# A change to a kernel

A Trainium2 kernel in raw Bass. Each change is traced through the code before it is run; then its result is given, and at the end why.

## The inputs

From the reference program:

~~~python
kernel_name = 'mk_adaln_d1_jaxref_r4_555c22'
~~~

The reference program's inputs, by name, type and shape:

~~~text
L0_attn_x: float32 [4, 512, 512]
L0_attn_Wq: float32 [512, 2048]
L0_attn_bq: float32 [2048]
L0_attn_Wk: float32 [512, 2048]
L0_attn_bk: float32 [2048]
L0_attn_Wv: float32 [512, 2048]
L0_attn_bv: float32 [2048]
L0_attn_Wo: float32 [2048, 512]
L0_attn_bo: float32 [512]
L0_ffn_gate_weight: float32 [8, 512]
L0_ffn_w_gate: float32 [8, 352, 512]
L0_ffn_w_up: float32 [8, 352, 512]
L0_ffn_w_down: float32 [8, 512, 352]
L0_ffn_sw_gate: float32 [704, 512]
L0_ffn_sw_up: float32 [704, 512]
L0_ffn_sw_down: float32 [512, 704]
L0_c: float32 [4, 512]
L0_wmod: float32 [512, 3072]
~~~

## The kernel

This version passes the check below. Parts that the changes do not touch are left out, as marked.

~~~python
from contextlib import ExitStack
import numpy as np
import concourse.bass as bass
from concourse import mybir
F32 = mybir.dt.float32
F32R = mybir.dt.float32r
I32 = mybir.dt.int32
U32 = mybir.dt.uint32
ALU = mybir.AluOpType
ACT = mybir.ActivationFunctionType
AX_X = mybir.AxisListType.X
P = 128
D = 512
DC = D // P
B = 4
T = 512
TT = T // P
NT = B * TT
N = B * T
H = 16
HP = H // 2
# ... lines 22 to 24 left out
E = 8
F = 352
FC = 3
FK = [P, P, F - 2 * P]
NX = E + 2
WG, WU, WD = 0, DC * F, 2 * DC * F
WE = 2 * DC * F + FC * D
# ... lines 32 to 59 left out
PT_AT = [0, T, 2 * T]
PT_BANKS = [4, 5, 0]
S_PARTS = [(0, 1), (2,), (3,)]
# ... lines 63 to 65 left out
PT_LEN = [T, T, 2 * P]
# ... lines 67 to 74 left out
    [("plain", 0), ("plain", 1), 0, ("plain", 2), ("plain", 3)]
    + [v for v in range(1, NV) if UNITS[HALVES[v][0]][0] == "q"])}
# ... lines 77 to 87 stand in the diff
G_SUM, W_SUM, U_SUM, C22, C11, C12, C21 = 1, 2, 3, 4, 5, 6, 7
def sum_count(v, what):
# ... lines 90 to 112 left out
def coefficients():
    e, t, j = np.arange(E), np.arange(NT), np.arange(NSLOT)
    rows = {
# ... lines 116 to 128 left out
def adaln_layer(nc, x, wq, bq, wk, bk, wv, bv, wo, bo, gate_t, wexp, c_t, wmod, ident_in, causal_in,
                tri_in, coef_in, out):
    ctx = ExitStack()
    with ctx:
        def sem(name):
            return ctx.enter_context(nc.semaphore(name))
        def sbuf(scope, name, shape, dt=F32):
            return scope.enter_context(nc.sbuf_tensor(name, shape, dt))
# ... lines 137 to 139 left out
        q_d = dram("q_transposed", (B, H, P, T))
        k_d = dram("keys", (NIT, P, 2, 2, T))
        h_d = dram("h_parts", (2, 2, P, 2, T))
# ... lines 143 to 146 left out
        bank = [ctx.enter_context(nc.psum_tensor(f"bank{i}", [P, T], F32)) for i in range(8)]
        ident = sbuf(ctx, "ident", [P, P])
        causal = sbuf(ctx, "causal", [P, P])
        bq_c = sbuf(ctx, "bq_c", [P, H])
        bk_c = sbuf(ctx, "bk_c", [P, H])
        bv_c = sbuf(ctx, "bv_c", [P, H])
        modc = sbuf(ctx, "modc", [P, 2, DC, B])
        bo_b = sbuf(ctx, "bo_b", [P, D])
        acc = sbuf(ctx, "acc", [P, NT, D])
        mh = sbuf(ctx, "minus_half", [P, TT])
        stat = sbuf(ctx, "stat", [P, TT, 6])
        mv = sbuf(ctx, "mean_var", [P, TT, 2])
        ve = sbuf(ctx, "var_eps", [P, TT])
        rs0 = sbuf(ctx, "rstd_seed", [P, TT])
# ... lines 161 to 166 stand in the diff
            return acc_cols[:, at:at + width].rearrange(f"p ({dims}) -> p {dims}", **sizes)
        stage = [chunks(s * DC * D, "c n", c=DC, n=D) for s in range(3)]
        x_in = chunks(3 * DC * D, "i n", i=TT, n=D)
        w_x = chunks(3 * DC * D, "c n", c=DC, n=D)
        raw = [chunks(k * DC * 2 * P, "c n", c=DC, n=2 * P) for k in range(2)]
        s_raw = chunks(DC * D, "s c n", s=4, c=2, n=P)
        ct = [acc_cols[:, at:at + T] for at in (DC * D + 2 * T, DC * D + 3 * T)]
        e1_s, g_s, w_s, u_s = (acc_cols[:, 2 * DC * D + k * T:2 * DC * D + (k + 1) * T] for k in range(4))
        s12 = ExitStack()
        h_hi = sbuf(s12, "h_hi", [P, B * DC, T], F32R)
        h_lo = sbuf(s12, "h_lo", [P, B * DC, T], F32R)
        s1 = ExitStack()
# ... lines 179 to 181 left out
        t_both = [sbuf(s1, "t_parts0", [P, 12, T], F32R)]
# ... lines 183 to 185 left out
        t_both.append(sbuf(s1, "t_parts1", [P, 12, T], F32R))
        u_hi, u_lo = [], []
        for k in range(2):
            u_hi.append(sbuf(s1, f"unit_hi{k}", [P, 4 * D], F32R))
            u_lo.append(sbuf(s1, f"unit_lo{k}", [P, 4 * D], F32R))
        s1k = ExitStack()
# ... lines 192 to 212 stand in the diff
                return (h_hi, h_lo)[which][:, (2 * k + 1) * DC:(2 * k + 1) * DC + 2, :]
            at = 6 * which + {3: 0, 4: 2, 2: 4}[j]
# ... lines 215 to 226 left out
        k_even = sbuf(s2, "k_even", [P, 2, 2, T], F32R)
        q_hi = sbuf(s2, "q_hi", [P, 2, T], F32R)
        q_lo = sbuf(s2, "q_lo", [P, 2, T], F32R)
        k_odd = sbuf(s2, "k_odd", [P, 2, 2, T], F32R)
# ... lines 231 to 305 left out
        modw_ld = {0: sem("modw_ld0"), 1: sem("modw_ld1"), 3: sem("modw_ld_later"), 2: sem("modw_ld2")}
        modw_ld[4] = modw_ld[5] = modw_ld[3]
# ... lines 308 to 314 left out
        mod_full = sem("mod_full")
        mod_ev = sem("mod_ev")
        mod_st = sem("mod_st")
        modt_full = sem("modt_full")
        modc_ok = sem("modc_ok")
# ... lines 320 to 334 left out
        t_ok = sem("t_ok")
# ... lines 336 to 339 left out
        q_ev = sem("q_ev")
# ... lines 341 to 354 left out
        acc_ok = sem("acc_ok")
# ... lines 356 to 364 left out
        s_exp = sem("s_exp")
# ... lines 366 to 429 left out
        def wait_apart(eng, *waits):
            waits = [(s, v if isinstance(v, int) else eng.to_reg(v)) for s, v in waits]
            eng.wait_ge(c_ld, 16)
            for s, v in waits:
                eng.wait_ge(s, v)
# ... lines 435 to 440 left out
        def walk_steps(eng, step):
            step(0, 0, True, False)
            with eng.Fori(0, HP - 1) as p:
# ... lines 444 to 458 left out
        k_v = k_d.rearrange("n p k h t -> p n (k h t)")
        def stage1_over(eng):
# ... lines 461 to 467 stand in the diff
        def finished(i):
            return f_ok, i + 1
        @block.sync
        def _(sp):
            sp.dma_start(c_in[:, :, :], c_t.rearrange("(c p) b -> p c b", p=P)).then_inc(c_ld, 16)
            def mod_weights(m, to):
                sp.dma_start(to, wmod_v[:, :, m * D:(m + 1) * D]).then_inc(modw_ld[m], 16)
# ... lines 475 to 478 left out
            mod_weights(0, stage[0])
            for t in range(TT):
                sp.dma_start(x_in[:, t, :], x_t[:, t, :]).then_inc(x0_ld[t], 16)
            mod_weights(1, stage[1])
# ... lines 483 to 488 left out
            mod_weights(3, mod_early[:, 0])
            mod_weights(2, mod_early[:, 1])
            sp.dma_start(xs[1], x_t[:, TT:2 * TT, :]).then_inc(x_ld[0], 16)
            sp.wait_ge(mod_full, 1)
            raw_weights(0)
# ... lines 494 to 503 stand in the diff
                for which, part in enumerate((h_hi, h_lo)):
# ... lines 505 to 508 left out
            def plain(b):
                for j in range(4):
                    sp.wait_ge(q_ev, b * 4 + j + 1)
# ... lines 512 to 514 left out
                if b == 1:
                    store_mod(3)
            def half(v):
                i, s = HALVES[v]
                kind, pair = UNITS[i]
                if v in RAW:
# ... lines 521 to 532 stand in the diff
                                              ((half_ok, sum_count(v, C11)), b0, 0, 0),
# ... lines 534 to 537 left out
                else:
                    kv = K_NO[v]
                    for k, (done, count, b, h) in enumerate(((k22_ok, kv + 1, b1, 1), (kl_ok, 3 * kv + 1, b0, 0),
                                                             (kl_ok, 3 * kv + 2, b1, 0), (kl_ok, 3 * kv + 3, b0, 1))):
                        e = ring_slot(4 * kv + k)
                        sp.wait_ge(done, count)
# ... lines 544 to 549 stand in the diff
                    sp.wait_ge(w_full, 7 * (NV - 2))
# ... lines 551 to 595 left out
            def load_shared(k, at, end):
                src = slice(E * WE + at, E * WE + end)
                for w, wx_d in ((w_hi, wx_hi_d), (w_lo, wx_lo_d)):
                    if k == 0:
                        sp.dma_start(w[:, 0:WUA].bitcast(F32).rearrange("p (c n) -> p c n", c=DC)[:, :, 0:F],
                                     wx_d[:, src].rearrange("p (c n) -> p c n", c=DC)).then_inc(we_ld[k], 16)
                    else:
                        to = slice(at + DC * E, end + DC * E)
                        sp.dma_start(w[:, to].bitcast(F32), wx_d[:, src]).then_inc(we_ld[k], 16)
            def step(p, b, first, last):
                n = p * B + b
                tail = b - 1 if isinstance(p, int) and p == HP - 1 else -1
                if tail == 2:
# ... lines 609 to 620 left out
                if b == 1 and count:
# ... lines 622 to 627 stand in the diff
                        load_xr(tail)
# ... lines 629 to 643 left out
                if not last and tail != 1:
                    sp.wait_ge(q_ok, n * 2 + 4)
# ... lines 646 to 651 stand in the diff
                    sp.wait_ge(h2_st, 16)
                    load_xin(0)
                    load_xr(tail)
                    sp.wait_ge(v_full, NIT * 2)
                    for k in range(2):
# ... lines 657 to 671 stand in the diff
            def load_w(e, s):
# ... lines 673 to 730 left out
            for i, t in enumerate(GATHER):
                sp.wait_ge(*finished(i))
                sp.dma_start(out_t[:, t, :], acc[:, t, :]).then_inc(out_st, 16)
            sp.wait_ge(out_st, 16 * NT)
        @block.gpsimd
        def _(pool):
# ... lines 737 to 741 left out
            def sums(i):
                w, k = raw[i % 2], 4 * i
                pool.wait_ge(raw_ld[i % 2], 16 * (i // 2 + 1))
                pool.wait_ge(*((ul_ok, 2 * i) if i else (mod_full, 2)))
                w11, w12, w21, w22 = (w[:, c:c + 2, h * P:(h + 1) * P] for h in range(2) for c in (0, 2))
                pool.tensor_tensor(s_raw[:, 0], w21, w22, ALU.add).then_inc(sum_ok, 1)
                pool.tensor_tensor(s_raw[:, 2], w11, w21, ALU.subtract).then_inc(sum_ok, 1)
                pool.wait_ge(sum_ok, k + 1)
                pool.tensor_tensor(s_raw[:, 1], s_raw[:, 0], w11, ALU.subtract).then_inc(sum_ok, 1)
                pool.wait_ge(sum_ok, k + 3)
                pool.tensor_tensor(s_raw[:, 3], w12, s_raw[:, 1], ALU.subtract).then_inc(sum_ok, 1)
            seed(0)
# ... lines 754 to 761 stand in the diff
            q_nat_lo = q_lo[:, :, :].rearrange("p h (r j) -> p h r j", j=H)
# ... lines 763 to 769 left out
            def half(v):
                if v in SUMS:
                    sums(SUMS[v])
                if v in K_NO:
# ... lines 774 to 777 left out
                    for k, src in ((1, e1_s), (2, ct[0]), (3, ct[1])):
# ... lines 779 to 781 left out
                        pool.tensor_tensor(ring[e][:, 1, :], src, ring[e][:, 0, :].bitcast(F32),
# ... lines 783 to 791 left out
            def c_pre(b, tiles=range(TT)):
                for t in tiles:
                    a = acc[:, b * TT + t, :]
                    pool.wait_ge(wo_add, (NIT - B + b) * TT + t + 1)
                    pool.tensor_tensor(a, a, mods[:, b, 0, :], ALU.mult).then_inc(x1_scaled, 1)
# ... lines 797 to 803 left out
            def c_rows(b, t):
                row, n = h2[:, t, :], b * TT + t + 1
                pool.wait_ge(c_xa, n)
                pool.tensor_tensor(row, row, mods[:, b, 2, :], ALU.mult).then_inc(c_scaled, 1)
                pool.wait_ge(c_scaled, n)
                pool.tensor_tensor(row, row, mods[:, b, 1, :], ALU.add).then_inc(h2_ok, 1)
            def c_seed_of(b):
# ... lines 811 to 815 left out
                pool.tensor_tensor(nt1[:, :], rs0[:, :], rs0[:, :], ALU.mult).then_inc(c_seed, 1)
                pool.wait_ge(c_seed, b * C_SEED + 2)
                pool.tensor_tensor(nt2[:, :], nt1[:, :], ve[:, :], ALU.mult).then_inc(c_seed, 1)
                pool.wait_ge(c_seed, b * C_SEED + 3)
                pool.tensor_scalar(nt1[:, :], nt2[:, :], -0.5, 1.5, ALU.mult, ALU.add).then_inc(c_seed, 1)
                pool.wait_ge(c_seed, b * C_SEED + 4)
                pool.tensor_tensor(rstd[:, :], nt1[:, :], rs0[:, :], ALU.mult).then_inc(c_seed, 1)
                pool.wait_ge(c_seed, b * C_SEED + 5)
                pool.tensor_tensor(nt2[:, :], mv[:, :, 0], rstd[:, :], ALU.mult).then_inc(c_seed, 1)
                pool.wait_ge(c_seed, b * C_SEED + 6)
                pool.tensor_scalar(nt1[:, :], nt2[:, :], -1.0, None, ALU.mult).then_inc(c_seed, 1)
            def step(p, b, first, last):
# ... lines 828 to 831 left out
                tail = b - 1 if at_end else -1
# ... lines 833 to 839 left out
                def bias_rows(m):
                    for t in range(m * TT, m * TT + TT):
                        pool.tensor_copy(acc[:, t, :], bo_b[:, :]).then_inc(acc_ok, 1)
# ... lines 843 to 850 left out
                if first:
                    split_q(1)
                    pool.wait_ge(kh_ok, 4 * NK)
                    bias_rows(1)
# ... lines 855 to 868 left out
                if tail == 1:
# ... lines 870 to 875 stand in the diff
                    loaded(0)
                    c_pre(0)
                if tail == 1:
# ... lines 879 to 882 left out
                if tail == 2:
# ... lines 884 to 894 left out
            def add_y(t, n, s):
                wait_apart(pool, (y_gb, n + 1))
                pool.tensor_tensor(acc[:, bass.ds(t, 1), :], acc[:, bass.ds(t, 1), :], y_sb[:, s, :].unsqueeze(1),
# ... lines 898 to 932 left out
            def tile_match(c):
                pool.wait_ge(tile_eq_ok, c + 1)
                pool.tensor_tensor(tile_hot[:, c, :, :], tile_eq[:, c, :, :],
                                   cf("token", NT).unsqueeze(2).to_broadcast([P, NT, NOH]),
                                   ALU.mult).then_inc(tile_hot_ok, 1)
# ... lines 938 to 982 left out
        def _(act):
            act.wait_ge(c_ld, 16)
            act.activation(c_silu[:, :, :], c_in[:, :, :], ACT.Silu).then_inc(silu_c, 1)
            for m in range(2):
                act.wait_ge(mod_full, m + 1)
                act.activation(mod_row[m], bank[(6, 0)[m]][0:B, :], ACT.Copy).then_inc(mod_ev, 1)
            def hidden(b, i):
                act.wait_ge(modc_ok, 2)
                if b >= 2:
                    act.wait_ge(t_ok, 4)
                act.wait_ge(tx_full, b * TT + i + 1)
                src = bank[turned_bank(b, i)]
                for c in range(DC):
                    ins = act.activation(hr[:, b % 2, c, i * P:(i + 1) * P], src[:, c * P:(c + 1) * P], ACT.Identity,
                                         bias=modc[:, 0, c, b:b + 1], scale=modc[:, 1, c, b:b + 1])
                ins.then_inc(hf_a, 1)
            def high(b, i):
                act.wait_ge(*hidden_ok(b, i))
                act.activation(h_hi[:, b * DC:(b + 1) * DC, i * P:(i + 1) * P], hr[:, b % 2, :, i * P:(i + 1) * P],
                               ACT.Copy).then_inc(hhi_ok, 1)
            def t_high(k, parts):
                for j in parts:
# ... lines 1005 to 1008 left out
                    act.activation(t_part(j, k, 0), t_raw(j), ACT.Copy).then_inc(t_hi_ok, 1)
            def unit_high(i):
# ... lines 1011 to 1016 left out
                act.activation(nat[0][s], raw[i % 2], ACT.Copy).then_inc(uh_ok, 1)
                act.wait_ge(sum_ok, 4 * i + 4)
                act.activation(s_w[0][s], s_raw, ACT.Copy).then_inc(uh_ok, 1)
# ... lines 1020 to 1028 stand in the diff
            high(0, 1)
            hidden(0, 3)
            high(0, 2)
            high(0, 3)
            act.wait_ge(const_ld, 5 * 16)
            def plain(b):
                for j in range(4):
                    act.wait_ge(q_full, b * 4 + j + 1)
                    if b:
# ... lines 1038 to 1044 stand in the diff
                        act.wait_ge(mod_full, 4)
                        act.activation(mod_raw, bank[7][0:B, :], ACT.Copy)
                        act.activation(mod_row[3], bank[6][0:B, :], ACT.Copy).then_inc(mod_ev, 1)
# ... lines 1048 to 1054 left out
            def bias_rows(b):
                act.activation(acc[:, b * TT:(b + 1) * TT, :], bo_b[:, :].unsqueeze(1).to_broadcast([P, TT, D]),
                               ACT.Copy).then_inc(acc_ok, 1)
            def half(v):
# ... lines 1059 to 1067 left out
                act.activation(e1_s, bank[half_banks(v)[0]][:, :], ACT.Copy).then_inc(e1_ok, 1)
                if v in PREPARE:
# ... lines 1070 to 1082 stand in the diff
                        n = 4 * K_NO[v] + k
                        e = ring_slot(n)
# ... lines 1085 to 1091 stand in the diff
                        act.activation(ring[e][:, 0, :], src, ACT.Copy).then_inc(kh_ok, 1)
            stage1_order(plain, half)
            stage1_over(act)
            def step(p, b, first, last):
                n = p * B + b
                def exps(i, m):
                    h, rows = i // 3, S_PARTS[i % 3]
# ... lines 1099 to 1101 left out
                    for r in rows:
                        at = ROW_AT[r] - ROW_AT[rows[0]]
# ... lines 1104 to 1107 left out
                    ins.then_inc(s_exp, 1)
                def normalise(i, m):
                    h, rows = i // 3, S_PARTS[i % 3]
                    act.wait_ge(inv_ok, m * 6 + (i + 1))
                    for r in rows:
                        part = prob[:, h, ROW_AT[r]:ROW_AT[r] + (r + 1) * P]
                        ins = act.activation(part, part, ACT.Copy, scale=row_inv[:, h, r:r + 1])
                    ins.then_inc(p_ok, 1)
                def v_part(g):
# ... lines 1117 to 1119 left out
                    act.activation(v_hi[:, 2 * g:2 * g + 2, :], bank[g][:, :].rearrange("p (i n) -> p i n", i=2),
                                   ACT.Copy).then_inc(v_hi_ok, 1)
                def pt_part(h, g):
# ... lines 1123 to 1125 left out
                    act.activation(pt_hi[:, h, PT_AT[g]:PT_AT[g] + PT_LEN[g]], bank[PT_BANKS[g]][:, 0:PT_LEN[g]],
                                   ACT.Copy).then_inc(pt_hi_ok, 1)
                def o_part(h):
                    free = [(wo_full, n * TT)] if h == 0 and not first else []
                    wait_apart(act, *free, (o_full, n * 2 + (h + 1)))
# ... lines 1131 to 1196 left out
            def job(n, s, prev, nxt, tile=None, route=False):
                act.wait_ge(gt_full, n + 1)
                if route:
                    act.activation(lg[:, bass.ds(n, 1), :], bank[0][:, F:WGA].unsqueeze(1), ACT.Copy).then_inc(lg_ok, 1)
# ... lines 1201 to 1216 left out
            def y_part(m, s):
# ... lines 1218 to 1220 left out
                act.activation(y_sb[:, s, :], bank[4 + s][:, :], ACT.Copy).then_inc(y_ev, 1)
# ... lines 1222 to 1257 left out
        def _(pe):
            def mm3(dst, terms):
                k, last = 0, 3 * len(terms) - 1
                for sh, sl, mh_, ml in terms:
                    for a, m in ((sh, mh_), (sh, ml), (sl, mh_)):
                        ins = pe.matmul(dst, a, m, start=(k == 0), stop=(k == last))
# ... lines 1264 to 1272 stand in the diff
                    ins = pe.matmul(bank[to][0:B, :], c_silu[:, c, :], w[:, c, :], start=(c == 0), stop=(c == DC - 1))
                ins.then_inc(mod_full, 1)
            def transposes(b, i):
# ... lines 1276 to 1279 left out
                for c in range(DC):
                    dst = bank[turned_bank(b, i)]
                    ins = pe.transpose(dst[:, c * P:(c + 1) * P], xs[b][:, i, c * P:(c + 1) * P], ident[:, :])
                ins.then_inc(tx_full, 1)
            mod_piece(0, stage[0], 6)
            mod_piece(1, stage[1], 0)
            pe.wait_ge(const_ld, 5 * 16)
            transposes(0, 0)
            for m in range(2):
                pe.wait_ge(mod_ev, m + 1)
                for c in range(DC):
                    ins = pe.transpose(bank[7][:, (m * DC + c) * B:(m * DC + c + 1) * B],
                                       mod_row[m][:, c * P:(c + 1) * P], ident[0:B, 0:B])
            ins.then_inc(modt_full, 1)
            for i in range(1, TT):
                transposes(0, i)
# ... lines 1296 to 1303 stand in the diff
                for j in range(4):
                    if PLAIN_FREE[b][j]:
                        pe.wait_ge(*PLAIN_FREE[b][j])
                    mm3(bank[PLAIN_BANKS[b][j]][:, :],
# ... lines 1308 to 1312 left out
                    if (b, j) == (2, 1):
                        pe.wait_ge(*reader(0, 6))
                        for i in range(TT):
                            transposes(3, i)
            def half(v):
                i, s = HALVES[v]
                k = (i + 1) % 2
                to = half_banks(v)
                if v == 0:
                    free = [(mod_ev, 3), (modc_ok, 2)] + [(q_ev, 5 + j) for j in range(4)] + [reader(0, 0)]
                else:
                    free = []
# ... lines 1325 to 1333 stand in the diff
                def sum_w(j):
                    return [[part[k][:, j, c, :] for part in s_w] for c in range(2)]
                def rows(c0):
                    return [(h_hi[:, at + c0 + c, :], h_lo[:, at + c0 + c, :]) for c in range(2)]
                def t_rows(j):
                    hi, lo = (t_part(j, s, which) for which in range(2))
                    return [(hi[:, c, :], lo[:, c, :]) for c in range(2)]
                def product(j, ws, ms):
                    if free[j]:
                        pe.wait_ge(*free[j])
                    q = 0
                    for (a_hi, a_lo), (m_hi, m_lo) in zip(ws, ms):
                        for a, m in ((a_hi, m_hi), (a_hi, m_lo), (a_lo, m_hi)):
                            ins = pe.matmul(bank[to[j]][:, :], a, m, start=q == 0, stop=q == 5)
                            q += 1
                    ins.then_inc(w_full, 1)
                def t_ready(j):
                    if v < 2:
                        pe.wait_ge(t_ok, 4 * s + j)
                pe.wait_ge(ul_ok, 2 * i + 1)
                product(0, plain_w(0, 0), rows(0))
# ... lines 1355 to 1376 stand in the diff
            def out_tile(m, pair, i, after):
                if i == 0:
# ... lines 1379 to 1385 left out
            def step(p, b, first, last):
                n = p * B + b
                def scores(i, m, s):
                    h, rows = i // 3, S_PARTS[i % 3]
# ... lines 1390 to 1394 left out
                    if not (first and m is n):
                        pe.wait_ge(s_exp, m * 6 + (i - 1))
                    elif i in S_AGAIN:
                        pe.wait_ge(s_exp, S_AGAIN[i])
                    for r in rows:
                        w = (r + 1) * P
                        at = ROW_AT[r] - ROW_AT[rows[0]]
                        dst = bank[s_bank(i, first and m is n)][:, at:at + w]
                        for k, (a, key) in enumerate(((q_hi, 0), (q_hi, 1), (q_lo, 0))):
                            ins = pe.matmul(dst, a[:, h, r * P:w], k_both[s][:, key, h, 0:w], start=(k == 0),
                                            stop=(k == 2))
                    ins.then_inc(s_full, 1)
                def values(t):
# ... lines 1408 to 1414 left out
                    rows = slice(t * P, (t + 1) * P)
# ... lines 1416 to 1434 left out
                def weigh(h):
                    if not first:
                        pe.wait_ge(o_ok, n * 2 + (h - 1))
                    for g, blocks in enumerate(PT_GROUPS):
                        pe.wait_ge(pt_ok, n * 6 + (3 * h + g + 1))
                        pe.wait_ge(v_ok, n * 2 + (1 if g == 0 else 2))
                        for k, at in blocks:
# ... lines 1442 to 1444 left out
                            for q, (a, m) in enumerate(((v_hi, pt_hi), (v_hi, pt_lo), (v_lo, pt_hi))):
                                ins = pe.matmul(bank[6 + h][:, k * P:T], a[:, k, vals], m[:, h, cols],
                                                start=(k == 0 and q == 0), stop=(g == 2 and q == 2))
                    ins.then_inc(o_full, 1)
                def project(i):
                    if not first:
                        free = [None, (v_ok, n * 2 + 1), (wo_add, n * TT - 3), (wo_add, n * TT - 2)][i]
                        out_tile(n - 1, p if b > 0 else p - 1, i, free)
# ... lines 1453 to 1470 left out
                project(3)
                scores(5, n, here)
# ... lines 1473 to 1479 stand in the diff
                if not last:
                    scores(0, n + 1, there)
                else:
                    turn_rows(0, 0, loaded(0, 0, False))
# ... lines 1484 to 1489 stand in the diff
                if not (isinstance(n, int) and n == 0):
                    pe.wait_ge(xt_ok, n)
# ... lines 1492 to 1501 left out
            def half(n, s, wofs, which, route):
# ... lines 1503 to 1506 left out
                at = (WG, WUA if route else WU)[which]
# ... lines 1508 to 1524 left out
            def down(m, s, wofs, free, at=WD):
                pe.wait_ge(ht_ok, m + 1)
                if free:
                    pe.wait_ge(*free)
# ... lines 1529 to 1591 left out
            for n in range(NT + 1, R0):
                job(n, n % 2, W1, W1, free=(y_gb, n - 2),
                    amid=(lambda: slot_tokens(TOKENS_AT.index(n))) if n in TOKENS_AT else None)
# ... lines 1595 to 1603 left out
            for r in range(NSLOT):
                n = r + R0
                pe.wait_ge(w_ready, r + 1)
                job(n, r % 2, at[r], at[r - 1] if r else W1, free=(y_gb, n - 2) if r < 3 else (y_ev, r - 2),
                    gathered=r + 1 < NSLOT, ahead=lambda: next_offset(r + 1))
            pe.wait_ge(w_ld[0], 32 * (E // 2 + 1))
            job(Z0, 1, 0, at[NSLOT - 1], free=(y_ev, NSLOT - 2))
            for n in range(Z0 + 1, NJ):
                k = n - Z0
                job(n, n % 2, 0, 0, nxt=n + 1 < NJ, free=(y_ev, NSLOT + k - 2) if k < 3 else (y_gb, R0 + k - 2))
# ... lines 1614 to 1616 left out
        def _(dve):
            dc = [0]
            def link(ins):
                dc[0] += 1
# ... lines 1621 to 1638 stand in the diff
                for i in range(TT):
# ... lines 1640 to 1647 left out
            def normalise(b):
                dve.wait_ge(ln_var, b + 1)
                dve.wait_ge(ln_seed, b + 1)
                seed = ln_rs0[:, b, :]
                link(dve.tensor_tensor(nt1[:, :], seed, seed, ALU.mult))
                link(dve.tensor_tensor(nt2[:, :], nt1[:, :], ln_ve[:, b, :], ALU.mult))
                link(dve.tensor_scalar(nt1[:, :], nt2[:, :], -0.5, 1.5, ALU.mult, ALU.add))
                link(dve.tensor_tensor(rstd[:, :], nt1[:, :], seed, ALU.mult))
                for i in range(TT):
                    dve.tensor_scalar(xs[b][:, i, :], xs[b][:, i, :], ln_mv[:, b, i, 0:1], rstd[:, i:i + 1],
                                      ALU.subtract, ALU.mult).then_inc(xn_ok, 1)
            def hidden(b, i):
                dve.wait_ge(tx_full, b * TT + (i + 1))
                if b >= 2:
                    dve.wait_ge(t_ok, 4)
                src = bank[turned_bank(b, i)]
                for c in range(DC):
                    ins = dve.tensor_scalar(hr[:, b % 2, c, i * P:(i + 1) * P], src[:, c * P:(c + 1) * P],
                                            modc[:, 1, c, b:b + 1], modc[:, 0, c, b:b + 1], ALU.mult, ALU.add)
                ins.then_inc(hf_d, 1)
            def h_low(b, i):
                dve.wait_ge(hhi_ok, b * TT + (i + 1))
                to = (slice(None), slice(b * DC, (b + 1) * DC), slice(i * P, (i + 1) * P))
                dve.tensor_tensor(h_lo[to], hr[:, b % 2, :, i * P:(i + 1) * P], h_hi[to].bitcast(F32), ALU.subtract)\
                    .then_inc(hlo_ok, 1)
# ... lines 1673 to 1682 left out
            def t_low(k, parts):
                for j in parts:
                    dve.wait_ge(t_hi_ok, 4 * k + (2, 3, 4, 1).index(j) + 1)
                    dve.tensor_tensor(t_part(j, k, 1), t_raw(j), t_part(j, k, 0).bitcast(F32),
                                      ALU.subtract).then_inc(t_ok, 1)
# ... lines 1688 to 1696 left out
            normalise(0)
            dve.wait_ge(modt_full, 1)
            cols = modc[:, :, :, :].rearrange("p m c b -> p m (c b)")
            for m in range(2):
                dve.tensor_scalar(cols[:, m, :], bank[7][:, m * DC * B:(m + 1) * DC * B], float(m), None,
                                  ALU.add).then_inc(modc_ok, 1)
            dve.wait_ge(modc_ok, 2)
            hidden(0, 0)
            dve.wait_ge(wq0_hi_ok, 1)
            dve.tensor_tensor(wq0_lo, stage[2], wq0_hi.bitcast(F32), ALU.subtract).then_inc(wq0_ok, 1)
            for i in range(TT):
                h_low(0, i)
            stats(1)
            normalise(1)
            hidden(1, 0)
            hidden(1, 2)
            for i in range(TT):
                h_low(1, i)
            stats(2)
# ... lines 1716 to 1723 stand in the diff
                kind, pair = UNITS[i]
                p1, p6, p7, p5, p2, p3, p4 = (bank[j][:, :] for j in half_banks(v))
                bias = bq_c if kind == "q" else bk_c
                ba, bb = (bias[:, 2 * pair + h:2 * pair + h + 1] for h in range(2))
                if kind == "q":
                    d11, d12, d21, d22 = (q_out[:, k, :] for k in range(4))
                else:
                    d11, d12, d21, d22 = e1_s, ct[0], ct[1], g_s
                def free(slot):
                    if kind == "q":
                        dve.wait_ge(q_st[slot], 16 * Q_NO[v])
                def total(dst, src, bias_, part):
                    dve.scalar_tensor_tensor(out=dst, in0=src, scalar=bias_, in1=part, op0=ALU.add, op1=ALU.add)                        .then_inc(half_ok, 1)
# ... lines 1737 to 1741 left out
                if v == 0:
                    hidden(2, 0)
                dve.wait_ge(half_ok, sum_count(v, G_SUM))
                dve.wait_ge(w_full, 7 * v + 3)
# ... lines 1746 to 1751 stand in the diff
                dve.wait_ge(half_ok, sum_count(v, W_SUM if kind == "q" else U_SUM))
                total(d22, p5, bb, w_s)
# ... lines 1754 to 1760 stand in the diff
                if kind == "k":
# ... lines 1762 to 1766 left out
                free(1)
                if kind == "k" and K_NO[v]:
                    dve.wait_ge(kl_ok, 3 * K_NO[v])
# ... lines 1770 to 1784 stand in the diff
                if v == NV - 2:
# ... lines 1786 to 1789 left out
            def plain(b):
                if b == 2:
                    hidden(3, 0)
                    hidden(3, 2)
                    for i in range(TT):
# ... lines 1795 to 1802 stand in the diff
                if bias is None:
                    dve.tensor_tensor(dst, src, hi.bitcast(F32), ALU.subtract).then_inc(done, 1)
                else:
                    dve.scalar_tensor_tensor(out=dst, in0=src, scalar=bias, in1=hi.bitcast(F32),
                                             op0=ALU.add, op1=ALU.subtract).then_inc(done, 1)
            def step(p, b, first, last):
                n = p * B + b
                def maxima(i, m):
                    h, rows = i // 3, S_PARTS[i % 3]
                    dve.wait_ge(s_full, m * 6 + (i + 1))
                    at_bank = bank[s_bank(i, first and m is n)]
                    if len(rows) == 2:
                        diag = at_bank[:, 0:3 * P].rearrange("p (k n) -> p k n", k=3)[:, 0:3:2, :]
                        mask = causal[:, :].unsqueeze(1).to_broadcast([P, 2, P])
                    else:
                        diag = at_bank[:, rows[0] * P:(rows[0] + 1) * P]
# ... lines 1819 to 1821 left out
                    for r in rows:
                        at = ROW_AT[r] - ROW_AT[rows[0]]
# ... lines 1824 to 1827 left out
                    cols = slice(rows[0], rows[-1] + 1)
                    dve.tensor_scalar(neg_max[:, h, cols], row_max[:, h, cols], -SCALE, None,
                                      ALU.mult).then_inc(s_neg, 1)
                def invert(i, m):
                    h, rows = i // 3, S_PARTS[i % 3]
                    dve.wait_ge(s_exp, m * 6 + (i + 1))
# ... lines 1834 to 1889 left out
                for g in range(3):
# ... lines 1891 to 1896 stand in the diff
                    c_moments(0)
# ... lines 1898 to 1904 left out
                o_part(1)
# ... lines 1906 to 1912 stand in the diff
                src = bank[out_banks(m)[i]]
                dve.tensor_tensor(acc[:, t, :], acc[:, t, :], src[:, :], ALU.add).then_inc(wo_add, 1)
            def c_stats(b, t):
                dve.wait_ge(x1_ok, b + 1)
                dve.bn_stats(stat[:, t, :], acc[:, b * TT + t, :]).then_inc(c_stat, 1)
# ... lines 1918 to 1942 left out
            def y_part(m, s, b):
# ... lines 1944 to 1946 left out
                dve.tensor_tensor(y_sb[:, s, :].unsqueeze(1), bank[4 + s][:, :].unsqueeze(1),
                                  gb_row(b), ALU.mult).then_inc(y_gb, 1)
            def job(n, s, prev, nxt, b_prev=None, after_xt=None, after_mid=None, after_ht=None):
# ... lines 1950 to 1957 left out
                dve.tensor_tensor(h_mid[:, s, :], gate_s[:, s, :], bank[1][:, 0:F], ALU.mult).then_inc(mid_ok, 1)
# ... lines 1959 to 2144 left out
            def finish_tile(i):
# ... lines 2146 to 2148 left out
                dve.tensor_tensor(acc[:, t, :], acc[:, t, :], a, ALU.add).then_inc(f_ok, 1)
# ... lines 2150 to 2169 left out
            dve.tensor_tensor(acc[:, NT - 1, :], acc[:, NT - 1, :], a, ALU.add).then_inc(f_ok, 1)
def _experts(w_gate, w_up, w_down, sw_gate, sw_up, sw_down):
    out = np.zeros((P, NX, WE), w_gate.dtype)
    for e in range(NX):
# ... lines 2174 to 2180 left out
        rows = np.zeros((FC * P, D), d.dtype)
# ... lines 2182 to 2211 left out
~~~

## The check

Each version is built for the chip and then run in the instruction-level simulator with its race detector on. The run must end, and the outputs must be finite and agree with the reference within bounds. A version can fail by a data race, a semaphore race, a deadlock, NaN or inf, wrong values, a read of memory that it has not written, or a refusal by the build. The simulator fills memory that was never written with NaN and refuses most reads of bytes that still belong to an earlier tile.

## Change 1, to the kernel above

~~~diff
--- before.py
+++ after.py
@@ -77,11 +77,12 @@
 PREPARE = {1: 1, **{2 * i: i + 1 for i in range(1, NU - 1)}}
 SUMS = {2 * i - 3: i for i in range(2, NU)}
 RAW = {2 * (i - 2): i for i in range(2, NU)}
-MOD_AFTER = {4: 2, 8: 4, 12: 5}
-MOD_ORDER = [0, 1, 3, 2, 4, 5]
+MOD_AFTER = {2: 2, 3: 5}
+MOD_ORDER = [0, 1, 3, 2, 5, 4]
+MOD_EV = {0: 1, 1: 2, 3: 3, "raw5": 4, 2: 5, 5: 6, 4: 7}
 MOD_DONE = 20
 assert MOD_DONE in K_NO and MOD_DONE > max(MOD_AFTER) + 2
-PLAIN_BANKS = [[0, 1, 2, 3], [0, 1, 2, 3], [7, 0, 1, 2], [3, 6, 7, 0]]
+PLAIN_BANKS = [[0, 1, 2, 3], [0, 1, 2, 3], [0, 1, 2, 7], [3, 6, 7, 0]]
 BANK_SEQ = [1, 2, 4, 5, 3, 6, 7, 0]
 def half_banks(v):
     return [6, 7, 0, 1, 2, 3, 6] if v == 0 else [BANK_SEQ[(7 * (v - 1) + k) % 8] for k in range(7)]
@@ -161,6 +162,7 @@
         nt1 = sbuf(ctx, "newton1", [P, TT])
         nt2 = sbuf(ctx, "newton2", [P, TT])
         rstd = sbuf(ctx, "rstd", [P, TT])
+        c_silu = sbuf(ctx, "c_silu", [P, DC, B])
         acc_cols = acc[:, :, :].rearrange("p t d -> p (t d)")
         def chunks(at, dims, **sizes):
             width = int(np.prod(list(sizes.values())))
@@ -192,21 +194,23 @@
         s1r = ExitStack()
         k_ring = sbuf(s1r, "k_ring", [P, 4, 2, T], F32R)
         s1r.close()
-        sbuf(s1k, "k_ring_first", [P, 3, 2, T], F32R)
+        sbuf(s1k, "k_ring_first", [P, 2, 2, T], F32R)
+        mod_raw5 = sbuf(s1k, "mod_raw5", [B, D])[:, :]
+        sbuf(s1k, "k_ring_rest", [P, T])
         mod_a = sbuf(s1k, "mod_a", [B, D])[:, :]
         mod_s = sbuf(s1k, "mod_s", [B, D])[:, :]
         s1k.close()
         hr = sbuf(s1, "h_raw", [P, 2, DC, T])
         q_out = sbuf(s1, "q_out", [P, 4, T])
         c_in = sbuf(s1, "c_in", [P, DC, B])
-        c_silu = sbuf(s1, "c_silu", [P, DC, B])
         ln_mv = sbuf(s1, "ln_mean_var", [P, B, TT, 2])
         ln_ve = sbuf(s1, "ln_var_eps", [P, B, TT])
         ln_rs0 = sbuf(s1, "ln_rstd_seed", [P, B, TT])
         mod_raw = sbuf(s1, "mod_raw", [B, D])[:, :]
         s1.close()
         ring = [k_ring[:, e] for e in range(4)]
-        mod_row = {0: q_out[0:B, 2, :], 1: q_out[0:B, 3, :], 3: ct[0][0:B, :], 2: mod_a, 4: mod_a, 5: mod_a}
+        mod_row = {0: q_out[0:B, 2, :], 1: q_out[0:B, 3, :], 3: ct[0][0:B, :], 2: mod_a, 5: mod_a,
+                   4: acc[0:B, NT - TT, :]}
         xs = [x_in] + [x_later[:, b] for b in range(B - 1)]
         def t_part(j, k, which):
             if j == 1:
@@ -461,7 +465,7 @@
             eng.wait_ge(w_full, 7 * NV)
             eng.wait_ge(half_ok, sum_count(NV - 1, C21))
             eng.wait_ge(k22_ok, NK)
-            eng.wait_ge(mod_ev, 6)
+            eng.wait_ge(mod_ev, MOD_EV[5])
         def reader(v, k):
             return ((e1_ok, v + 1) if k == 0 else
                     (half_ok, sum_count(v, (None, G_SUM, W_SUM, C22, C11, C12, C21)[k])))
@@ -494,10 +498,12 @@
             sp.dma_start(xs[2], x_t[:, 2 * TT:3 * TT, :]).then_inc(x_ld[1], 16)
             sp.dma_start(xs[3], x_t[:, 3 * TT:4 * TT, :]).then_inc(x_ld[2], 16)
             raw_weights(1)
+            sp.wait_ge(mod_full, 4)
+            mod_weights(5, w_x)
             def store_q(b, j, s):
                 sp.dma_start(q_v[:, b, j, :], q_out[:, s, :]).then_inc(q_st[s], 16)
             def store_mod(m):
-                sp.wait_ge(mod_ev, MOD_ORDER.index(m) + 1)
+                sp.wait_ge(mod_ev, MOD_EV[m])
                 sp.dma_start(mod_d[:, m * D:(m + 1) * D], mod_row[m]).then_inc(mod_st, 16)
             def store_h(k):
                 sp.wait_ge(hlo_ok, 2 * TT * (k + 1))
@@ -521,12 +527,9 @@
                     sp.wait_ge(ul_ok, 2 * (RAW[v] - 2) + 1)
                     sp.wait_ge(sum_ok, 4 * (RAW[v] - 1))
                     raw_weights(RAW[v])
-                if v - 2 in MOD_AFTER:
-                    m = MOD_AFTER[v - 2]
-                    store_mod(m)
-                    if m < 5:
-                        sp.wait_ge(mod_full, MOD_ORDER.index(m) + 1)
-                        mod_weights(MOD_ORDER[MOD_ORDER.index(m) + 1], w_x)
+                if v == 2:
+                    sp.wait_ge(mod_full, MOD_ORDER.index(5) + 1)
+                    mod_weights(4, w_x)
                 b0, b1 = 2 * s, 2 * s + 1
                 if kind == "q":
                     for ready, b, h, slot in (((half_ok, sum_count(v, C22)), b1, 1, 3),
@@ -544,6 +547,8 @@
                         sp.dma_start(k_d[pair * B + b, :, :, h, :], ring[e].bitcast(F32)).then_inc(k_st[e], 16)
                         if v == NV - 1 and k == 0:
                             first_loads()
+                if v in MOD_AFTER:
+                    store_mod(MOD_AFTER[v])
                 if v == 3:
                     sp.dma_start(bo_b[:, :], bo.to_broadcast([P, D])).then_inc(bo_ld, 16)
                 if v == NV - 3:
@@ -622,6 +627,8 @@
                     for q in range(2):
                         sp.wait_ge(ch_ok, p * 18 + (at + q - 1))
                         load_chunk(q)
+                if tail == 0:
+                    sp.wait_ge(mod_st, 4 * 16)
                 if tail >= 0:
                     load_mods(tail)
                     if not last:
@@ -646,6 +653,8 @@
                     load_q(p if b < B - 2 else p + 1, (b + 2) % B)
                 for q in range(2, count):
                     chunk(q)
+                if first:
+                    store_mod(4)
                 if last:
                     sp.wait_ge(v_full, (NIT - 1) * 2)
                     store_h2(0, 0, 1)
@@ -657,15 +666,14 @@
                         sp.wait_ge(ch_st[k], 16 * NCH)
                     load_shared(0, WG, WU)
                     store_h2(0, 1, 2)
-                    load_shared(1, WU, WD)
                     sp.wait_ge(h2_st, 32)
                     load_xin(1)
+                    load_shared(1, WU, WD)
                     load_shared(2, WD, WE)
                     store_h2(0, 2, TT)
                     sp.wait_ge(h2_st, 48)
                     load_xin(2)
                     load_xin(3)
-            sp.wait_ge(mod_st, 4 * 16)
             walk_steps(sp, step)
             load_mods(3)
             load_xr(3)
@@ -754,8 +762,8 @@
             pool.wait_ge(wq0_ld, 16)
             pool.tensor_copy(wq0_hi, stage[2]).then_inc(wq0_hi_ok, 1)
             seed(1)
+            sums(0)
             seed(2)
-            sums(0)
             sums(1)
             seed(3)
             q_nat_hi = q_hi[:, :, :].rearrange("p h (r j) -> p h r j", j=H)
@@ -870,6 +878,8 @@
                     c_seed_of(0)
                 if first:
                     bias_rows(2)
+                    pool.wait_ge(mod_st, 4 * 16)
+                    bias_rows(3)
                 for q in range(2, count):
                     chunk(q)
                 if tail == 0:
@@ -1020,9 +1030,10 @@
             def batch(b):
                 hidden(b, 1)
                 high(b, 0)
+                high(b, 1)
                 hidden(b, 3)
-                for i in range(1, TT):
-                    high(b, i)
+                high(b, 2)
+                high(b, 3)
             hidden(0, 1)
             high(0, 0)
             hidden(0, 2)
@@ -1038,7 +1049,7 @@
                         act.wait_ge(q_st[j], 16 * Q_NO["plain", b])
                     act.activation(q_out[:, j, :], bank[PLAIN_BANKS[b][j]][:, :], ACT.Identity,
                                    bias=bq_c[:, j:j + 1]).then_inc(q_ev, 1)
-                    if b == 0 and j == 2:
+                    if b == 0 and j == 1:
                         batch(1)
                     if b == 0 and j == 3:
                         unit_high(0)
@@ -1070,13 +1081,13 @@
                     unit_high(PREPARE[v])
                 if v == 0:
                     batch(2)
+                    act.wait_ge(mod_full, MOD_ORDER.index(5) + 1)
+                    act.activation(mod_raw5, bank[7][0:B, :], ACT.Copy).then_inc(mod_ev, 1)
                 if v == NV - 3:
                     act.wait_ge(bo_ld, 16)
                     act.wait_ge(ul_ok, 2 * NU)
                     bias_rows(0)
                 if v == NV - 2:
-                    act.wait_ge(mod_full, 6)
-                    bias_rows(3)
                     act.activation(ln_rs0[:, 0, 0:1], ident[:, 0:1], ACT.Exp)
                 if kind == "k":
                     for k, (done, src) in enumerate(((C22, g_s), (C11, e1_s), (C12, ct[0]), (C21, ct[1]))):
@@ -1085,7 +1096,7 @@
                         if ring_uses(e, n):
                             act.wait_ge(k_st[e], 16 * ring_uses(e, n))
                         elif e == 3:
-                            act.wait_ge(mod_st, 4 * 16)
+                            act.wait_ge(mod_st, 3 * 16)
                         elif n == 0:
                             act.wait_ge(t_ok, 8)
                         act.wait_ge(half_ok, sum_count(v, done))
@@ -1264,9 +1275,9 @@
                         k += 1
                 return ins
             pe.wait_ge(silu_c, 1)
-            MOD_FREE = {3: (mod_ev, 1), 2: (modc_ok, 2), 4: (mod_ev, 4), 5: (mod_ev, 5)}
+            MOD_FREE = {3: (mod_ev, 1), 2: (modc_ok, 2), 5: reader(0, 1), 4: (s_exp, 3)}
             def mod_piece(m, w, to):
-                pe.wait_ge(modw_ld[m], {4: 32, 5: 48}.get(m, 16))
+                pe.wait_ge(modw_ld[m], {5: 32, 4: 48}.get(m, 16))
                 if m in MOD_FREE:
                     pe.wait_ge(*MOD_FREE[m])
                 for c in range(DC):
@@ -1296,8 +1307,8 @@
             mod_piece(3, mod_early[:, 0], 6)
             mod_piece(2, mod_early[:, 1], 7)
             PLAIN_FREE = [[None] * 4, [(q_ev, j + 1) for j in range(4)],
-                          [reader(0, 1), reader(0, 2), reader(0, 3), reader(0, 4)],
-                          [reader(0, 5), reader(0, 6), (q_ev, 9), (q_ev, 10)]]
+                          [reader(0, 2), reader(0, 3), reader(0, 4), (mod_ev, MOD_EV["raw5"])],
+                          [reader(0, 5), reader(0, 6), (q_ev, 12), (q_ev, 9)]]
             def plain(b):
                 pe.wait_ge(hlo_ok, b * TT + TT)
                 pe.wait_ge(wq0_ok, 1)
@@ -1325,9 +1336,7 @@
                     for j in range(7):
                         m = 7 * (v - 1) + j - 8
                         free.append(reader(m // 7 + 1, m % 7) if m >= 0 else
-                                    [(q_ev, 11), (q_ev, 12), None, None, (q_ev, 13), (q_ev, 14), (q_ev, 15), (q_ev, 16)][m])
-                if v - 1 in MOD_AFTER and MOD_AFTER[v - 1] != 2:
-                    free[5] = (mod_ev, MOD_ORDER.index(MOD_AFTER[v - 1]) + 1)
+                                    [(q_ev, 10), (q_ev, 11), None, None, (q_ev, 13), (q_ev, 14), (q_ev, 15), (q_ev, 16)][m])
                 at = 2 * s * DC
                 def plain_w(c0, h):
                     return [[part[k][:, c0 + c, h * P:(h + 1) * P] for part in nat] for c in range(2)]
@@ -1355,22 +1364,22 @@
                 pe.wait_ge(ul_ok, 2 * i + 2)
                 t_ready(1)
                 product(1, sum_w(1), t_rows(2))
+                t_ready(2)
+                product(2, sum_w(2), t_rows(3))
+                t_ready(4 if s else 3)
+                product(3, sum_w(0), t_rows(1))
+                product(4, plain_w(2, 0), rows(2))
                 if v == 0:
                     transposes(2, 0)
                     transposes(2, 1)
-                t_ready(2)
-                product(2, sum_w(2), t_rows(3))
-                t_ready(4)
-                product(3, sum_w(0), t_rows(1))
+                product(5, sum_w(3), rows(DC + 2))
                 if v == 0:
                     transposes(2, 2)
                     transposes(2, 3)
-                product(4, plain_w(2, 0), rows(2))
-                product(5, sum_w(3), rows(DC + 2))
+                t_ready(4)
                 product(6, plain_w(2, 1), t_rows(4))
-                if v in MOD_AFTER and MOD_AFTER[v] != 2:
-                    pe.wait_ge(*reader(v, 4))
-                    mod_piece(MOD_AFTER[v], w_x, half_banks(v + 1)[5])
+                if v == 0:
+                    mod_piece(5, w_x, 7)
             stage1_order(plain, half)
             assert half_banks(NV - 1) == [7, 0, 1, 2, 4, 5, 3]
             pe.wait_ge(half_ok, sum_count(NV - 1, W_SUM))
@@ -1473,7 +1482,9 @@
                 if first:
                     values(3)
                 turn(0)
-                if not first:
+                if first:
+                    mod_piece(4, w_x, 7)
+                else:
                     values(2)
                     values(3)
                 turn(1)
@@ -1484,6 +1495,8 @@
                 weigh(0)
                 if not last:
                     scores(1, n + 1, there)
+                if first:
+                    pe.wait_ge(mod_ev, MOD_EV[4])
                 weigh(1)
             def turn_rows(n, s, rows_in):
                 pe.wait_ge(*rows_in)
@@ -1621,18 +1634,14 @@
                 ins.then_inc(dchain, 1)
                 dve.wait_ge(dchain, dc[0])
             def mod_piece(m, src):
-                dst = mod_row[m]
-                dve.wait_ge(mod_full, MOD_ORDER.index(m) + 1)
+                dve.wait_ge(mod_ev, MOD_EV["raw5"])
                 dve.wait_ge(mod_st, 16 * (MOD_ORDER.index(m) - 2))
-                if m == 4:
-                    dve.tensor_scalar(dst, src, 1.0, None, ALU.add).then_inc(mod_ev, 1)
-                else:
-                    link(dve.tensor_scalar(mod_a, src, -1.0, None, ALU.mult))
-                    link(dve.tensor_tensor(mod_a, mod_a, src, ALU.max))
-                    link(dve.tensor_scalar(mod_a, mod_a, 0.25, None, ALU.max))
-                    link(dve.tensor_scalar(mod_s, src, 0.0, 2.0, ALU.is_ge, ALU.mult))
-                    dve.scalar_tensor_tensor(out=dst, in0=mod_s, scalar=-1.0, in1=mod_a,
-                                             op0=ALU.add, op1=ALU.mult).then_inc(mod_ev, 1)
+                link(dve.tensor_scalar(mod_a, src, -1.0, None, ALU.mult))
+                link(dve.tensor_tensor(mod_a, mod_a, src, ALU.max))
+                link(dve.tensor_scalar(mod_a, mod_a, 0.25, None, ALU.max))
+                link(dve.tensor_scalar(mod_s, src, 0.0, 2.0, ALU.is_ge, ALU.mult))
+                dve.scalar_tensor_tensor(out=mod_row[m], in0=mod_s, scalar=-1.0, in1=mod_a,
+                                         op0=ALU.add, op1=ALU.mult).then_inc(mod_ev, 1)
             def stats(b):
                 if b:
                     dve.wait_ge(x_ld[b - 1], 16)
@@ -1716,8 +1725,6 @@
             t_sums(0)
             unit_low(0)
             sums_low(0)
-            t_low(0, (2, 3, 4))
-            normalise(2)
             dve.wait_ge(const_ld, 5 * 16)
             def half(v):
                 i, s = HALVES[v]
@@ -1746,6 +1753,8 @@
                 dve.tensor_tensor(w_s, p7, g_s, ALU.add).then_inc(half_ok, 1)
                 if v in PREPARE:
                     unit_low(PREPARE[v])
+                if v == 0:
+                    hidden(2, 2)
                 dve.wait_ge(w_full, 7 * v + 4)
                 dve.tensor_tensor(u_s, p5, g_s, ALU.add).then_inc(half_ok, 1)
                 free(3)
@@ -1754,7 +1763,8 @@
                 if v in PREPARE:
                     sums_low(PREPARE[v])
                 if v == 0:
-                    hidden(2, 2)
+                    for j in range(TT):
+                        h_low(2, j)
                 free(0)
                 dve.wait_ge(w_full, 7 * v + 5)
                 total(d11, p2, ba, e1_s)
@@ -1770,15 +1780,12 @@
                 dve.wait_ge(half_ok, sum_count(v, U_SUM))
                 dve.wait_ge(w_full, 7 * v + 6)
                 total(d12, p3, ba, u_s)
-                if v == 0:
-                    for j in range(TT):
-                        h_low(2, j)
                 free(2)
                 dve.wait_ge(w_full, 7 * v + 7)
                 total(d21, p4, bb, w_s)
                 if v in MOD_AFTER:
                     m = MOD_AFTER[v]
-                    mod_piece(m, mod_raw if m == 2 else bank[half_banks(v + 1)[5]][0:B, :])
+                    mod_piece(m, mod_raw if m == 2 else mod_raw5)
                 if v == 0:
                     stats(3)
                     normalise(3)
@@ -1795,8 +1802,12 @@
                         h_low(3, i)
                     t_sums(1)
                     t_low(1, (2, 3, 4))
-                if b % 2:
-                    t_low(b // 2, (1,))
+                if b == 1:
+                    t_low(0, (2, 3, 1))
+                    normalise(2)
+                    t_low(0, (4,))
+                if b == 3:
+                    t_low(1, (1,))
             stage1_order(plain, half)
             stage1_over(dve)
             def low(dst, src, hi, bias, done):
@@ -1891,6 +1902,9 @@
                     pt_part(1, g)
                 if not last:
                     maxima(0, n + 1)
+                if first:
+                    dve.wait_ge(mod_full, MOD_ORDER.index(4) + 1)
+                    dve.tensor_scalar(mod_row[4], bank[7][0:B, :], 1.0, None, ALU.add).then_inc(mod_ev, 1)
                 if norm2:
                     c_stats(0, 2)
                     c_stats(0, 3)
@@ -1906,7 +1920,7 @@
                 if not last:
                     invert(0, n + 1)
                 if b == 1:
-                    dve.wait_ge(acc_ok, 2 + 2 * TT)
+                    dve.wait_ge(acc_ok, 1 + 3 * TT)
             def add_out(m, b, i):
                 dve.wait_ge(wo_full, m * TT + (i + 1))
                 t = b * TT + i
~~~

### Trace

1. Hunks, in order.
 - Constants: `MOD_AFTER` = {2: 2, 3: 5}; new `MOD_ORDER` and `MOD_EV`; `PLAIN_BANKS[2]` = [0, 1, 2, 7].
 - SBUF: `c_silu` moves to `ctx`. In scope `s1k`, the three ring slots become two, then `mod_raw5` and one T row. `mod_row[4]` becomes `acc[0:B, 12, :]`.
 - `stage1_over` waits `mod_ev` 6.
 - sync: piece 5 is loaded after `mod_full` 4, piece 4 at v == 2. Stores follow v = 2, 3 and step 0. A `mod_st` wait moves to tail 0. `load_shared(1)` goes after `h2_st` 32.
 - pool: `sums(0)` is earlier; `bias_rows(3)` comes after `mod_st` 64.
 - ACT: batch order; `batch(1)` at j == 1; `mod_raw5` copy in half 0; ring slot 3 waits `mod_st` 48.
 - PE: `MOD_FREE`, `PLAIN_FREE`, `free`, the places of `transposes(2, i)` and `t_ready` among the products, piece 5 in half 0, piece 4 in step 0.
 - DVE: `mod_piece`, `t_low` order, `hidden(2, 2)`, `h_low(2)`, piece 4, `acc_ok` 13.

2. Counts of `mod_ev`. ACT gives 1 (m=0), 2 (m=1), 3 (m=3) and 4 (raw5). DVE `mod_piece` first runs `dve.wait_ge(mod_ev, MOD_EV["raw5"])`, so 5 (m=2) and 6 (m=5) follow, and step 0 gives 7. `stage1_over` waiting on 6 is met before step 0. No increment from the two engines can swap.

3. `modw_ld[3]` is shared by pieces 3, 5, 4 at 16, 32, 48. The load of 5 is issued after `mod_full` 4, which piece 3 had to pass with its load landed. The load of 4 waits `mod_full` 5. Each threshold has one meaning.

4. Does loading piece 5 into `w_x` trample `x_in`? Both start at column 3*4*512 = 6144 of `acc_cols`. `x_in` is read by `transposes(0, i)`, issued on PE before pieces 3 and 2. PE matmuls complete in program order, so `mod_full` 4 covers those reads. `raw` (0..2047), `s_raw` (2048..3071), `ct` (3072..4095) and `e1_s` onward (4096..6143) stay clear.

5. t order for k = 0: DVE does 2, 3, 1, then 4. In half 0 (s=0), product 1 reads `t_rows(2)` after 1, product 2 reads `t_rows(3)` after 2, product 3 reads `t_rows(1)` after `t_ready(3)`, product 6 reads `t_rows(4)` after 4. For s=1 the order is 2, 3, 4, 1 and product 3 waits 4+4 = 8. All match.

6. Half 0, is there a cycle? DVE `hidden(2, 2)` needs `tx_full` 11, issued by PE after product 5. Product 5 writes bank 3 after `q_ev` 8, from plain 1 on ACT. ACT `hidden(2, 3)` needs `tx_full` 12. `h_low(2, j)` needs ACT's highs, which need those hiddens. PE needs nothing from the later DVE totals before the transposes. The free waits inside `transposes` are left out; nothing printed closes a loop.

7. Bank 7 in half 0: product 1 fills it and DVE reads it as `p6`. Piece 5 waits `reader(0, 1)`, the G_SUM that consumes it. ACT copies it after `mod_full` 5, and plain(2) j=3 waits `mod_ev` 4 before writing bank 7. Closed.

8. Other plain banks: batch 2 uses 0, 1, 2 after readers 2, 3, 4 (p7 bank 0, p5 bank 1, p2 bank 2). Batch 3: bank 3 after reader 5, bank 6 after reader 6, bank 7 after `q_ev` 12 (batch 2's j=3), bank 0 after `q_ev` 9. v=1's banks 1, 2 follow `q_ev` 10, 11. Consistent.

9. Where does `mod_raw5` live? `k_ring` is opened in `s1r` and closed, `s1k` is opened and closed at the same place, and then `hr = sbuf(s1, "h_raw", [P, 2, DC, T])` is allocated. `k_ring` takes 4*2*512*4 = 16384 bytes per partition, and `hr` takes 2*4*512*4 = 16384. So `hr[:, 0]` is bytes 0..8191 and `hr[:, 1]` is 8192..16383. The filler `k_ring_first` [2, 2, T] is 8192 bytes, so `mod_raw5` is bytes 8192..10239 on partitions 0..3, exactly `hr[0:4, 1, 0, :]`. `mod_a` stays at 12288, `hr[:, 1, 2]`. The ring's own wait `elif n == 0: act.wait_ge(t_ok, 8)` agrees with the ring lying over `hr`.

10. Is `hr[:, 1]` dead when `mod_raw5` is written? The write is ACT's, in half 0 after `batch(2)`. The read is DVE's `mod_piece(5, mod_raw5)` at the end of v = 3. Between them comes batch 3: `hidden(b, i)` writes `hr[:, b % 2, c, i * P:(i + 1) * P]`, and for b = 3 that is `hr[:, 1, 0..3, ...]`. DVE runs `hidden(3, 0)` in `plain(2)`. The order half 0, plain 2, plain 3, v = 1 is given by the printed Q_NO list, and v = 1 needs batch 3's t parts. So bytes 8192 onward are rewritten with batch 3 values before v = 3 in program order.

11. Is that DVE write at least ordered after ACT's copy? `hidden(3, 0)` waits `tx_full` 13 and `t_ok` 4. PE issues `transposes(3, i)` after plain(2) j=1, behind `reader(0, 6)` (DVE's own `half_ok`). PE's only printed wait on raw5 is at j=3, later. `hlo_ok` 12 depends on ACT's `high(2, 3)`, which stands before the copy. The turned-bank waits are left out, but batch 2's hiddens are also earlier than the copy on ACT. So ACT's write of `mod_raw5` and DVE's write of `hr[:, 1, 0, 0:128]` touch the same partitions and bytes with no order between them.

12. Which effect comes first? The unordered pair is met in plain 2. Later, at v = 3, piece 5 would no longer be in the bytes that DVE reads as `mod_raw5`. The older user of this area, `mod_a`, is written at v = 2, after `t_sums(1)` and DVE's `t_low(1, (2, 3, 4))` have read `hr`, so it does not share the fault.

13. Step 0: piece 4 goes to bank 7 after `s_exp` 3. `s_bank` is left out. `weigh(1)` waits `mod_ev` 7. `mod_row[4]` lies over `w_x` chunk 0, but DVE writes it after `mod_full` 6. pool's `bias_rows(3)` waits `mod_st` 64, and `acc_ok` 1 + 12 = 13 is the full total. sync's store needs only DVE and PE. No cycle in the printed lines.

14. Ring slot 3 now waits `mod_st` 48 (pieces 3, 2, 5 stored), which covers `mod_a`. Slot 2's first use is well past v = 3 if K halves come late; that order is left out.

15. Weighing: the `mod_raw5` overlap with `hr[:, 1]` is certain from the allocation arithmetic. Its first expression is the unordered ACT and DVE writes, with the loss of piece 5 behind it. The forecast is that the race detector stops the run.

Verdict before the run: it fails with a data race (chance of passing: 8 in 100).

### Result

The version failed with a data race.

~~~text
RaceCondition: Single-core race (core 0)
WRITE(h_raw) without proper synchronization with prior op WRITE(mod_raw5) which is Activation instruction #61, but this WRITE is only synchronized with Activation instructions through #60.
Prior Instruction I-3394 : ACT Activation wait:S[mod_full]>=5 out=[dt.float32@mod_raw5_set:[[512, 4], [1, 512]]] in=[dt.float32@bank7_set:[[512, 4], [1, 512]], 0, 1, 0] func=ActivationFunctionType.Copy  update:S[mod_ev]++1
Current Instruction I-17494 : DVE TensorScalarPtr wait:S[t_ok]>=4 out=[dt.float32@h_raw_set+2048:[[4096, 128], [1, 128]]] in=[dt.float32@bank4_set:[[512, 128], [1, 128]], dt.float32@modc_set+19:[[32, 128], [1, 1]], dt.float32@modc_set+3:[[32, 128], [1, 1]]] op0=AluOpType.mult reverse0=False op1=AluOpType.add reverse1=False apply_transpose=False is_tensor_scalar_addr=False is_scalar_tensor_tensor=False is_tensor_tensor_scan=False negate_second_output=False 
~~~

## Trying a fix

Step 10 finds it. The message's prior write is ACT's `mod_raw5` copy, after `mod_full` 5; the current one is DVE's `hidden(3, 0)`, whose `h_raw_set+2048` is `hr[:, 1, 0, 0:128]`. A wait alone would let batch 3 destroy piece 5, so the row needs bytes idle through v = 3: `bo_b` on partitions 0 to 3.

~~~diff
--- before.py
+++ after.py
@@ -195,7 +195,6 @@
         k_ring = sbuf(s1r, "k_ring", [P, 4, 2, T], F32R)
         s1r.close()
-        sbuf(s1k, "k_ring_first", [P, 2, 2, T], F32R)
-        mod_raw5 = sbuf(s1k, "mod_raw5", [B, D])[:, :]
-        sbuf(s1k, "k_ring_rest", [P, T])
+        sbuf(s1k, "k_ring_first", [P, 3, 2, T], F32R)
+        mod_raw5 = bo_b[0:B, :]
         mod_a = sbuf(s1k, "mod_a", [B, D])[:, :]
         mod_s = sbuf(s1k, "mod_s", [B, D])[:, :]
~~~

At v = 3 sync runs `store_mod(5)` before loading `bo_b`; its wait for `mod_ev` 6 follows DVE's last read of `mod_raw5`, so that overwrite is ordered. No space is added, and the filler still puts `mod_a` at byte 12288. The printed readers of `bo_b` come later. Risks are a left-out early user of `bo_b`, and a second fault in the moved transposes and `t_ready` waits among the products or in step 0 that this race hid. Passing looks somewhat more likely than not. Chance of passing: 68 in 100.

The patched version passed the check.

The run confirms the patched version as a whole in the simulator; it was not run on a chip. The try credits step 10 with the find, but the unordered pair of the message is found in step 11; step 10 finds the values that batch 3 overwrites. The patch cures the fault: `mod_raw5` leaves the bytes of `hr`, and no wait or space is added. It gives up nothing of the change, but `bo_b` must now be loaded after `store_mod(5)`, which sync's program order supplies. The pass also answers the forecast's doubt about left-out early users of `bo_b`, for the check only.

## Why change 1 failed

The rule comes from the message: a write needs an ordered path from the earlier write to the same bytes. Step 10 adds a second one, from the dataflow: no other write to those bytes may fall between a value's write and its last read.

Before the change there was no `mod_raw5`. DVE's `mod_piece` took piece 5 straight from its bank, and the scratch over `hr` was first written after half 4, when batch 3 was done with it.

A chip would be harmed (not run). The code makes DVE's read at v = 3 follow batch 3's writes to those bytes, so piece 5's values would be lost even if ACT's copy were ordered before `hidden(3, 0)`.

The trace in hindsight. Steps 9 and 11 decided it, and they hold; the message confirms the pair. The second effect, lost values at v = 3 in steps 10 and 12, was not run, because the race stopped the run first. The patched version does not have it, since `mod_raw5` no longer lies in `hr` and `bo_b` is loaded only after `mod_ev` 6. Steps 6, 13 and 14 rest partly on left-out lines (the waits in `transposes`, `s_bank`, the order of the K halves), and step 10 attaches the name `Q_NO` to a list whose head is left out. The failing run does not settle steps 13 and 14. The patched version keeps those parts, except that `mod_raw5` no longer lies in ring slot 2, and passes the check; so its pass does not test step 14's order of slot 2 against `mod_raw5`. Step 13's words that the store "needs only DVE and PE" are too narrow: PE's piece 4 waits for `s_exp` 3, which ACT gives.

To carry over. When two buffers share bytes, as when one is allocated after the other's scope has closed, compute both byte ranges. Check that their conflicting accesses to the shared bytes are ordered, and that no write to either buffer's shared bytes falls between the write of a value in the other and that value's last read.
